# A change to a kernel

A Trainium2 kernel in Tile. Each change is traced through the code before it is run; then its result is given, and at the end why.

## The inputs

From the reference program:

~~~python
kernel_name = 'mk_perceiver_d1_seqx_r4_4cc269'
~~~

The reference program's inputs, by name, type and shape:

~~~text
x: float32 [8, 64, 512]
ctx_2048: float32 [8, 1601, 512]
L0_xattn_ln_w: float32 [512]
L0_xattn_ln_b: float32 [512]
L0_xattn_wq: float32 [2048, 512]
L0_xattn_wq_scale: float32 []
L0_xattn_q_in_scale: float32 [512]
L0_xattn_wqx: float32 [2048, 512]
L0_xattn_wqx_scale: float32 []
L0_xattn_qx_in_scale: float32 [512]
L0_xattn_wk: float32 [1024, 512]
L0_xattn_wk_scale: float32 []
L0_xattn_k_in_scale: float32 [512]
L0_xattn_wv: float32 [1024, 512]
L0_xattn_wv_scale: float32 []
L0_xattn_v_in_scale: float32 [512]
L0_xattn_w_kv_x: float32 [2048, 512]
L0_xattn_qln_w: float32 [128]
L0_xattn_qln_b: float32 [128]
L0_xattn_kln_w: float32 [128]
L0_xattn_kln_b: float32 [128]
L0_xattn_qxln_w: float32 [128]
L0_xattn_qxln_b: float32 [128]
L0_xattn_kxln_w: float32 [128]
L0_xattn_kxln_b: float32 [128]
L0_xattn_wproj: float32 [512, 4096]
L0_xattn_proj_w_scale: float32 []
L0_xattn_proj_in_scale: float32 []
L0_xattn_proj_smooth: float32 [4096]
L0_attn_w_qkv: float32 [512, 8192]
L0_attn_w_z: float32 [512, 4096]
L0_attn_w_b: float32 [512, 32]
L0_attn_w_a: float32 [512, 32]
L0_attn_conv_w: float32 [8192, 4]
L0_attn_dt_bias: float32 [32]
L0_attn_a_log: float32 [32]
L0_attn_norm_w: float32 [128]
L0_attn_w_out: float32 [4096, 512]
L0_ffn_gate_w: float32 [8, 512]
L0_ffn_w1: float32 [8, 1024, 512]
L0_ffn_w2: float32 [8, 512, 1024]
L0_ffn_w3: float32 [8, 1024, 512]
~~~

## The kernel

This version passes the check below. Parts that the changes do not touch are left out, as marked.

~~~python
import math
from contextlib import ExitStack
import concourse.bass as bass
import concourse.tile as tile
from concourse import mybir
from concourse.masks import make_identity
F32 = mybir.dt.float32
F16 = mybir.dt.float16
BF = mybir.dt.bfloat16
U16 = mybir.dt.uint16
AF = mybir.ActivationFunctionType
ALU = mybir.AluOpType
AX = mybir.AxisListType
PSUM = bass.MemoryType.PSUM
DRAM = bass.MemoryType.DRAM
B, S, H, G, D, SC = 8, 64, 512, 8, 128, 1601
NTOK = B * S
TCH = [(t, min(128, SC - t)) for t in range(0, SC, 128)]
NT = len(TCH)
KBLK = [(0, 404), (404, 404), (808, 404), (1212, 389)]
SCP = NT * 128
ISQ = 1.0 / math.sqrt(D)
WS = 64.0
PSC = 1024.0
class Kern:
    CAP = 192
    def __init__(self, nc, tc, I, out, dbg=None):
        self.nc, self.tc, self.I, self.out, self.dbg = nc, tc, I, out, dbg or {}
        self.uid = 0
    def t(self, pool, shape, dt, tag, bufs=None):
        self.uid += 1
        kw = {} if bufs is None else {"bufs": bufs}
        return pool.tile(shape, dt, tag=tag, name=f"{tag}_{self.uid}", **kw)
    def dump(self, name, ap, where=None):
        if name in self.dbg:
            d = self.dbg[name]
            self.nc.sync.dma_start(d if where is None else d[where], ap)
    def rsqrt(self, pool, src, shape, tag):
        o = self.t(pool, shape, F32, tag)
        n = 1
        for s in shape[1:]:
            n *= s
        if len(shape) == 2:
            e = self.mhalf[: shape[0], :n]
        else:
            e = self.mhalf[: shape[0], :n].rearrange("p (a b) -> p a b", a=shape[1])
        self.nc.gpsimd.tensor_tensor(o, src, e, ALU.pow)
        return o
    def consts(self, pool):
        nc = self.nc
        self.ident = self.t(pool, [128, 128], F32, "ident")
        make_identity(nc, self.ident)
        self.mhalf = self.t(pool, [128, 64], F32, "mhalf")
        nc.gpsimd.memset(self.mhalf, -0.5)
        self.ones = self.t(pool, [128, 1], F16, "ones16")
        nc.gpsimd.memset(self.ones, 1.0)
    def col(self, pool, name, n, tag):
        t = self.t(pool, [128, n], F32, tag)
        self.nc.scalar.dma_start(t, self.I[name])
        return t
    def bc(self, pool, name, n, tag):
        t = self.t(pool, [128, n], F32, tag)
        self.nc.scalar.dma_start(t, self.I[name].broadcast_to([128, n]))
        return t
    def layer_stats(self, sp, x, n, eps, tag, bias_scale=1.0):
        nc = self.nc
        st = self.t(sp, [128, n, 6], F32, tag + "st")
        mv = self.t(sp, [128, n, 2], F32, tag + "mv")
        for c in range(n):
            nc.vector.bn_stats(st[:, c, :], x[:, c, :])
        for c in range(n):
            nc.vector.bn_aggr(mv[:, c, :], st[:, c, :])
        ve = self.t(sp, [128, n], F32, tag + "ve")
        nc.vector.tensor_scalar(ve, mv[:, :, 1], 1.0, eps, ALU.mult, ALU.add)
        rs = self.rsqrt(sp, ve, [128, n], tag + "rs")
        return mv, rs
    def normalize(self, out, x, mv, rs, n):
        for c in range(n):
            self.nc.vector.tensor_scalar(
                out[:, c, :], x[:, c, :], mv[:, c, 0:1], rs[:, c : c + 1], ALU.subtract, ALU.mult
            )
    def fp8(self, pool, y, out, shape, tag):
        nc = self.nc
        nc.vector.tensor_scalar(y, y, -448.0, None, ALU.max)
        e = self.t(pool, shape, BF, tag + "e", bufs=1)
        nc.vector.tensor_scalar(e.bitcast(U16), y.bitcast(U16), 0x7F80, None, ALU.bitwise_and)
        m = self.t(pool, shape, F32, tag + "m", bufs=1)
        nc.vector.tensor_scalar(m, e, 2.0**-6, 1.5 * 2.0**20, ALU.max, ALU.mult)
        s = self.t(pool, shape, F32, tag + "s", bufs=1)
        nc.vector.tensor_tensor(s, y, m, ALU.add)
        nc.gpsimd.tensor_tensor(out, s, m, ALU.subtract)
    def phase_x(self):
        nc, tc, I = self.nc, self.tc, self.I
        GP = 2
        f2 = lambda x: x.rearrange("p a b -> p (a b)")
        with ExitStack() as c:
            P = lambda n, b, **k: c.enter_context(tc.tile_pool(name=n, bufs=b, **k))
            one, sm, wk, cx = P("xone", 1), P("xsm", 3), P("xwk", 2), P("xcx", 2)
            pk, psc, po = P("xpk", 2, space=PSUM), P("xpsc", 2, space=PSUM), P("xpo", 2, space=PSUM)
            pv, px = P("xpv", 1, space=PSUM), P("xpx", 1, space=PSUM)
            names = ("qx", "q", "k", "v")
            lw, lb = self.col(one, "L0_xattn_ln_w", 4, "lw"), self.col(one, "L0_xattn_ln_b", 4, "lb")
            isc = {n: self.col(one, f"L0_xattn_{n}_in_scale", 4, "isc" + n) for n in names}
            wsc = {n: self.bc(one, f"L0_xattn_w{n}_scale", 1, "wsc" + n) for n in names}
            lnw = {n: self.col(one, f"L0_xattn_{n}ln_w", 1, "lnw" + n) for n in ("qx", "q", "k", "kx")}
            lnb = {n: self.col(one, f"L0_xattn_{n}ln_b", 1, "lnb" + n) for n in ("qx", "q", "k", "kx")}
            rsm = self.col(one, "L0_xattn_proj_smooth", 32, "rsm")
            nc.vector.reciprocal(rsm, rsm)
            nc.vector.tensor_scalar(rsm, rsm, 1.0 / (PSC * WS), None, ALU.mult)
            kw, kb = lnw["kx"], lnb["kx"]
            kb2 = [self.t(one, [128, 1], F16, f"kb{i}") for i in range(2)]
            nc.scalar.copy(kb2[0], kb)
            nc.vector.tensor_tensor(kb2[1], kb, kb2[0], ALU.subtract)
            def split_kv(j):
                for ic in range(4):
                    st = self.t(wk, [128, 8, 128], F32, "s")
                    nc.sync.dma_start(
                        f2(st), I["L0_xattn_w_kv_x"][ic * 128 : (ic + 1) * 128, j * 1024 : (j + 1) * 1024]
                    )
                    if j == 0:
                        m = self.t(sm, [128, 8], F32, "wm")
                        nc.vector.tensor_reduce(m, st, AX.X, ALU.add)
                        nc.vector.tensor_scalar(m, m, 1.0 / 128, None, ALU.mult)
                        nc.vector.tensor_tensor(st, st, m.unsqueeze(2).broadcast_to([128, 8, 128]), ALU.subtract)
                    hl = [self.t(wk, [128, 8, 128], F16, f"P{i}", bufs=1) for i in range(2)]
                    nc.scalar.activation(hl[0], st, AF.Copy, scale=WS)
                    nc.vector.scalar_tensor_tensor(out=hl[1], in0=st, scalar=WS, in1=hl[0], op0=ALU.mult, op1=ALU.subtract)
                    for i in range(2):
                        nc.sync.dma_start(self.kvD[j, :, :, i, ic, :].rearrange("g p d -> p g d"), hl[i])
            def load_kv(j, g):
                w = self.t(cx, [128, 2, 4, 128], F16, "wkx" if j == 0 else "wvx")
                nc.sync.dma_start(w, self.kvD[j, g])
                return w
            xc = [self.t(wk, [128, 2, 512], F32, f"pT{i}") for i in range(2)]
            for k in range(4):
                nc.sync.dma_start(xc[k // 2][:, k % 2, :], I["x"][k * 128 : (k + 1) * 128, :])
            for _ in range(2):
                for i in range(2):
                    mv, rs = self.layer_stats(sm, xc[i], 2, 1e-5, "la")
                    self.normalize(xc[i], xc[i], mv, rs, 2)
            hT = [self.t(wk, [128, 2, 512], F32, f"pT{i}") for i in range(2)]
            for ic in range(4):
                p = self.t(po, [128, 4, 128], F32, "po")
                for k in range(4):
                    nc.tensor.transpose(p[:, k, :], xc[k // 2][:, k % 2, ic * 128 : (ic + 1) * 128], self.ident)
                nc.scalar.activation(
                    hT[ic // 2][:, ic % 2, :], f2(p), AF.Identity, scale=lw[:, ic : ic + 1], bias=lb[:, ic : ic + 1]
                )
            def quantize(name):
                rsc = self.t(sm, [128, 4], F32, "rsc")
                nc.vector.reciprocal(rsc, isc[name])
                xq = self.t(one, [128, 4, 512], F16, "xq" + name)
                for ic in range(4):
                    for o in (slice(0, 256), slice(256, 512)):
                        y = self.t(wk, [128, 256], BF, "ybf", bufs=1)
                        nc.vector.tensor_scalar(
                            y, hT[ic // 2][:, ic % 2, o], rsc[:, ic : ic + 1], 448.0, ALU.mult, ALU.min
                        )
                        self.fp8(wk, y, xq[:, ic, o], [128, 256], "fo")
                return xq
            def norm_heads(p, name, n, q):
                st, mv = self.t(sm, [128, 4, 6], F32, "lst"), self.t(sm, [128, 4, 2], F32, "lmv")
                for a in range(n):
                    nc.vector.bn_stats(st[:, a, :], p[:, a, :])
                for a in range(n):
                    nc.vector.bn_aggr(mv[:, a, :], st[:, a, :])
                ve, nm = self.t(sm, [128, 4], F32, "lve"), self.t(sm, [128, 4], F32, "lnm")
                for a, w in ((slice(0, n), wsc[name]),) if name != "qk" else ((slice(0, 2), wsc["q"]), (slice(2, 3), wsc["k"])):
                    nc.vector.tensor_scalar(ve[:, a], mv[:, a, 1], w, w, ALU.mult, ALU.mult)
                nc.vector.tensor_scalar(ve[:, :n], ve[:, :n], 1e-5, None, ALU.add)
                rs = self.rsqrt(sm, ve[:, :n], [128, n], "lrs")
                for a, w in ((slice(0, n), wsc[name]),) if name != "qk" else ((slice(0, 2), wsc["q"]), (slice(2, 3), wsc["k"])):
                    nc.vector.tensor_scalar(rs[:, a], rs[:, a], w, None, ALU.mult)
                nc.vector.scalar_tensor_tensor(out=nm[:, :n], in0=mv[:, :n, 0], scalar=-1.0, in1=rs, op0=ALU.mult, op1=ALU.mult)
                for a in range(n):
                    nc.scalar.activation(q[:, a, :], p[:, a, :], AF.Identity, scale=rs[:, a : a + 1], bias=nm[:, a : a + 1])
            def parts(w, l, wst, s):
                nc.scalar.activation(w, wst, AF.Identity, scale=s)
                nc.vector.scalar_tensor_tensor(out=l, in0=wst, scalar=s, in1=w, op0=ALU.mult, op1=ALU.subtract)
            def queries(ob, xq):
                W = [self.t(wk, [128, 4, 512], F16, f"w{i}", bufs=1) for i in range(2)]
                for o in (slice(0, 256), slice(256, 512)):
                    wst = self.t(wk, [128, 4, 256], F32, "wst", bufs=1)
                    nc.sync.dma_start(
                        wst, I["L0_xattn_wqx"][:, ob * 512 + o.start : ob * 512 + o.stop].rearrange("(c p) o -> p c o", p=128)
                    )
                    for ic in range(4):
                        parts(W[0][:, ic, o], W[1][:, ic, o], wst[:, ic, :], isc["qx"][:, ic : ic + 1])
                for k in range(4):
                    p = self.t(psc, [128, 4, 128], F32, "psc")
                    for ic in range(4):
                        for j in range(2):
                            nc.tensor.matmul(
                                f2(p), xq[:, ic, k * 128 : (k + 1) * 128], W[j][:, ic, :],
                                start=(ic == 0 and j == 0), stop=(ic == 3 and j == 1),
                            )
                    q = self.t(wk, [128, 4, 128], F32, "pT1")
                    norm_heads(p, "qx", 4, q)
                    p2 = self.t(po, [128, 4, 128], F32, "po")
                    for a in range(4):
                        nc.tensor.transpose(p2[:, a, :], q[:, a, :], self.ident)
                    n32 = self.t(wk, [128, 2, 4, 64], F32, "oT0")
                    nc.scalar.activation(
                        n32, p2.rearrange("p a (b s) -> p b a s", b=2), AF.Identity, scale=lnw["qx"], bias=lnb["qx"]
                    )
                    st = [self.t(wk, [128, 2, 4, 64], F16, f"sqk{i}", bufs=1) for i in range(2)]
                    nc.scalar.copy(st[0], n32)
                    nc.gpsimd.tensor_tensor(st[1], n32, st[0], ALU.subtract)
                    for i in range(2):
                        nc.sync.dma_start(
                            self.qxD[2 * k : 2 * k + 2, i, :, ob * 4 : ob * 4 + 4, :].rearrange("b d h s -> d b h s"), st[i]
                        )
            xq, GW = {}, {}
            def group_weights(g):
                W = [self.t(wk, [128, 4, 512], F16, f"w{i}", bufs=1) for i in range(2)]
                for n, o, m in (("q", 0, 256), ("k", 256, 128), ("v", 384, 128)):
                    wst = self.t(wk, [128, 4, 256], F32, "wst", bufs=1)
                    nc.sync.dma_start(
                        wst[:, :, :m], I[f"L0_xattn_w{n}"][:, g * m : (g + 1) * m].rearrange("(c p) o -> p c o", p=128)
                    )
                    for ic in range(4):
                        parts(W[0][:, ic, o : o + m], W[1][:, ic, o : o + m], wst[:, ic, :m], isc[n][:, ic : ic + 1])
                GW[g] = W
# ... lines 224 to 228 left out
            def attend(g, k):
                W = GW[g]
                p = self.t(px, [128, 4, 128], F32, "px")
                for n, o, m in (("q", 0, 2), ("k", 2, 1), ("v", 3, 1)):
                    for ic in range(4):
                        for j in range(2):
                            nc.tensor.matmul(
                                f2(p[:, o : o + m, :]), xq[n][:, ic, k * 128 : (k + 1) * 128], W[j][:, ic, o * 128 : (o + m) * 128],
                                start=(ic == 0 and j == 0), stop=(ic == 3 and j == 1),
                            )
                v = [self.t(wk, [128, 128], F16, f"sv{i}", bufs=1) for i in range(2)]
                nc.scalar.activation(v[0], p[:, 3, :], AF.Identity, scale=vsc)
                nc.vector.scalar_tensor_tensor(out=v[1], in0=p[:, 3, :], scalar=vsc, in1=v[0], op0=ALU.mult, op1=ALU.subtract)
                q = self.t(wk, [128, 3, 128], F32, "sq32", bufs=1)
                norm_heads(p, "qk", 3, q)
                yield
                p = self.t(px, [128, 3, 128], F32, "px")
                for a in range(3):
                    nc.tensor.transpose(p[:, a, :], q[:, a, :], self.ident)
                n32 = self.t(wk, [128, 3, 128], F32, "sq32", bufs=1)
                nc.scalar.activation(n32[:, 0:2, :], p[:, 0:2, :], AF.Identity, scale=lnw["q"], bias=lnb["q"])
                nc.scalar.activation(n32[:, 2, :], p[:, 2, :], AF.Identity, scale=lnw["k"], bias=lnb["k"])
# ... lines 251 to 280 left out
                yield
            cT, cN, qx = {}, {}, {}
            def load(b):
                hs, ls = [], []
                for ic in range(4):
                    h, l = self.t(cx, [128, SC], F16, "cTh", bufs=5), self.t(cx, [128, SC], F16, "cTl", bufs=5)
                    for t0, tn in ((0, 401), (401, 400), (801, 400), (1201, 400)):
                        st = self.t(cx, [128, 512], F32, "cst")[:, :tn]
                        ts = slice(t0, t0 + tn)
                        nc.sync.dma_start(st, I["ctxT"][b, ic * 128 : (ic + 1) * 128, ts])
                        nc.scalar.copy(h[:, ts], st)
                        nc.gpsimd.tensor_tensor(l[:, ts], st, h[:, ts], ALU.subtract)
                    hs.append(h)
                    ls.append(l)
                cT[b] = (hs, ls)
            def load_n(b):
                hs, ls = [], []
                for t0, tn in TCH:
                    st = self.t(cx, [128, 512], F32, "cst")
                    nc.sync.dma_start(st[:tn], I["ctx"][b, t0 : t0 + tn, :])
                    h, l = self.t(cx, [128, 512], F16, "cNh", bufs=14), self.t(cx, [128, 512], F16, "cNl", bufs=14)
                    nc.scalar.copy(h[:tn], st[:tn])
                    nc.gpsimd.tensor_tensor(l[:tn], st[:tn], h[:tn], ALU.subtract)
                    hs.append(h)
                    ls.append(l)
                cN[b] = (hs, ls)
            def load_q(b):
                qx[b] = self.t(cx, [128, 2, 16, 64], F16, "qx", bufs=1)
                nc.sync.dma_start(qx[b], self.qxD[b].rearrange("i d h s -> d i h s"))
            st = {}
            def stage_k(n):
                b, g = divmod(n, G)
                kh, kl = self.t(wk, [128, SC], F16, "kh", bufs=3), self.t(wk, [128, SC], F16, "kl", bufs=3)
                sqh, sql = self.t(wk, [128, SCP], F16, "sqh", bufs=1), self.t(wk, [128, SCP], F16, "sql", bufs=1)
                nc.gpsimd.memset(sqh[:, SC:], 0.0)
                nc.gpsimd.memset(sql[:, SC:], 0.0)
                w = load_kv(0, g)
                for t0, tn in KBLK:
                    p = self.t(pk, [128, 512], F32, "pk")[:, :tn]
                    ts = slice(t0, t0 + tn)
                    for ic in range(4):
                        self.mm3(p, [w[:, i, ic, :] for i in range(2)], [z[ic][:, ts] for z in cT[b]], ic == 0, ic == 3)
                    nc.scalar.activation(kh[:, ts], p, AF.Identity, scale=kw)
                    sq = self.t(wk, [128, 404], F32, "sq")[:, :tn]
                    nc.scalar.activation(sq, p, AF.Square, scale=1.0 / 16)
                    nc.vector.scalar_tensor_tensor(
                        out=kl[:, ts], in0=p, scalar=kw, in1=kh[:, ts], op0=ALU.mult, op1=ALU.subtract
                    )
                    nc.gpsimd.tensor_scalar(sqh[:, ts], sq, 1.0, 0.0, ALU.mult, ALU.add)
                    nc.gpsimd.tensor_tensor(sql[:, ts], sq, sqh[:, ts], ALU.subtract)
                st[n] = dict(kh=kh, kl=kl, sqh=sqh, sql=sql)
            def stage_v(n):
# ... lines 333 to 335 left out
                for j in range(NT):
                    for i, q in enumerate((z["sqh"], z["sql"])):
                        nc.tensor.matmul(p[:, j : j + 1], q[:, j * 128 : j * 128 + 128], self.ones, start=i == 0, stop=i == 1)
                q2 = qx[b][:, :, 2 * g : 2 * g + 2, :].rearrange("p i h s -> p i (h s)")
                for i, (a, x) in enumerate(((0, 0), (0, 1), (1, 0))):
                    nc.tensor.matmul(p[:, 15:16], q2[:, a, :], kb2[x], start=i == 0, stop=i == 2)
# ... lines 342 to 346 left out
            def stage_b(n):
                z = st[n]
                p = self.t(pv, [NT, 128], F32, "pv")
                nc.tensor.transpose(p, z["r"], self.ident)
                rr = self.t(sm, [NT, 128], F32, "rr")
                nc.vector.tensor_copy(rr, p)
                nc.sync.dma_start(self.rsD[n].rearrange("o (j p) -> (o j) p", j=NT), rr)
                rb = self.t(wk, [128, SCP], F32, "rb", bufs=1)
                nc.sync.dma_start(rb, self.rsD[n].broadcast_to([128, SCP]))
                z["rb"] = rb
            def stage_s(n):
                b, g = divmod(n, G)
                z = st[n]
                q2 = qx[b][:, :, 2 * g : 2 * g + 2, :].rearrange("p i h s -> p i (h s)")
                s = self.t(wk, [128, SC], F32, "s")
                mx = self.t(sm, [128, 4], F32, "mx")
                for k, (t0, tn) in enumerate(KBLK):
                    p = self.t(psc, [128, 512], F32, "psc")[:, :tn]
                    ts = slice(t0, t0 + tn)
                    for i, (a, x) in enumerate(((0, "kh"), (0, "kl"), (1, "kh"))):
                        nc.tensor.matmul(p, q2[:, a, :], z[x][:, ts], start=i == 0, stop=i == 2)
                    nc.vector.tensor_tensor_reduce(
                        out=s[:, ts], in0=p, in1=z["rb"][:, ts], scale=1.0, scalar=-3e38, op0=ALU.mult, op1=ALU.max,
                        accum_out=mx[:, k : k + 1],
                    )
                m = self.t(sm, [128, 1], F32, "m")
                nc.vector.tensor_reduce(m, mx, AX.X, ALU.max)
                nc.vector.tensor_tensor(m, m, z["cq"], ALU.add)
                nb = self.t(sm, [128, 1], F32, "nb")
                nc.vector.tensor_scalar(nb, m, z["cq"], -ISQ, ALU.subtract, ALU.mult)
                su = self.t(sm, [128, 1], F32, "su")
                nc.scalar.activation(s, s, AF.Exp, bias=nb, scale=ISQ, accum_out=su)
                nc.vector.reciprocal(su, su)
                nc.vector.tensor_scalar(su, su, PSC, None, ALU.mult)
                P2 = [self.t(wk, [128, SCP], F16, f"P{i}", bufs=1) for i in range(2)]
                for x in P2:
                    nc.gpsimd.memset(x[:, SC:], 0.0)
                nc.vector.tensor_scalar(P2[0][:, :SC], s, su, None, ALU.mult)
                nc.vector.scalar_tensor_tensor(
                    out=P2[1][:, :SC], in0=s, scalar=su, in1=P2[0][:, :SC], op0=ALU.mult, op1=ALU.subtract
                )
                gi = n % GP
                if gi == 0:
                    pT[n // GP] = [self.t(wk, [128, NT, GP, 128], F16, f"pT{i}") for i in range(2)]
                for i in range(2):
                    nc.sync.dma_start_transpose(pT[n // GP][i][:, :, gi, :], P2[i])
                del st[n]
            pT = {}
            def stage_o(j):
                b, g0 = divmod(j * GP, G)
                d = pT.pop(j)
                oT = [self.t(wk, [128, 4, GP, 128], F16, f"oT{i}") for i in range(2)]
                w = [load_kv(1, g0 + gi) for gi in range(GP)]
                for ic in range(4):
                    p = self.t(po, [128, GP, 128], F32, "po")
                    cs = slice(ic * 128, ic * 128 + 128)
                    for k, (t0, tn) in enumerate(TCH):
                        self.mm3(p, [z[k][:tn, cs] for z in cN[b]], [z[:tn, k] for z in d], k == 0, k == NT - 1)
                    nc.scalar.copy(oT[0][:, ic], p)
                    nc.vector.tensor_tensor(oT[1][:, ic], p, oT[0][:, ic], ALU.subtract)
                p = self.t(po, [128, GP, 128], F32, "po")
                for gi in range(GP):
                    for ic in range(4):
                        self.mm3(p[:, gi, :], [w[gi][:, i, ic, :] for i in range(2)], [z[:, ic, gi, :] for z in oT], ic == 0, ic == 3)
                self.quant_out(wk, p, 2 * GP, rsm[:, 16 + 2 * g0 : 16 + 2 * g0 + 2 * GP], b, 16 + 2 * g0)
            split_kv(0)
            load(0)
            xqx = quantize("qx")
            for ob in range(4):
                queries(ob, xqx)
            split_kv(1)
            load_n(0)
            for m in ("q", "k", "v"):
                xq[m] = quantize(m)
            NN = B * G
            items = [(g, k) for g in range(G) for k in range(4)]
            todo = []
            for g, k in items:
                todo.append((g, k))
            gen = None
            nsteps, total = 0, 4 * len(items)
            for n in range(NN + 5):
                if n < NN:
                    stage_k(n)
                if n - 1 in range(0, NN, G):
                    load_q((n - 1) // G)
                if 0 <= n - 1 < NN:
                    stage_v(n - 1)
                if n % G == 2 and n // G + 1 < B:
                    load(n // G + 1)
                    load_n(n // G + 1)
                if 0 <= n - 2 < NN:
                    stage_s(n - 2)
                if n >= 4 and (n - 4) % GP == GP - 1:
                    stage_o((n - 4) // GP)
                if 0 <= n - 1 < NN:
                    stage_b(n - 1)
                while n >= 3 and nsteps < total and nsteps < (n - 2) * total / 56:
                    if gen is None:
                        g, k = todo.pop(0)
                        if k == 0:
                            group_weights(g)
                        gen = attend(g, k)
                    next(gen, None)
                    nsteps += 1
                    if nsteps % 4 == 0:
                        next(gen, None)
                        gen = None
    def quant_out(self, pool, po, nh, rsm, b, h0):
        nc = self.nc
        y32 = self.t(pool, [128, 4, 64], F32, "y32", bufs=1)
        pv = po.rearrange("p a (h s) -> p a h s", s=64)
        r = rsm.unsqueeze(1).broadcast_to([128, 2, 2]) if nh == 2 else rsm.rearrange("p (a h) -> p a h", a=2)
        nc.vector.tensor_tensor(
            y32.rearrange("p (a h) s -> p a h s", a=2), pv, r.unsqueeze(3).broadcast_to([128, 2, 2, 64]), ALU.mult
        )
        y = self.t(pool, [128, 4, 64], BF, "ybf", bufs=1)
        nc.vector.tensor_scalar(y, y32, 448.0, None, ALU.min)
        cq = self.t(pool, [128, 4, 64], F16, "cq")
        self.fp8(pool, y, cq, [128, 4, 64], "fo")
        if nh == 2:
            self.nc.sync.dma_start(self.cqD[:, b : b + 2, h0 : h0 + 2, :], cq.rearrange("p (b h) s -> p b h s", b=2))
        else:
            nc.sync.dma_start(self.cqD[:, b, h0 : h0 + nh, :], cq)
    def wblock(self, pool, src, scale, tag="wb", tagw=None, stb=1):
        nc = self.nc
        st = self.t(pool, [128, 4, 512], F32, tag + "s", bufs=stb)
        nc.sync.dma_start(st, src.rearrange("(c p) o -> p c o", p=128))
        tagw = tagw or tag
        h, l = self.t(pool, [128, 4, 512], F16, tagw + "h"), self.t(pool, [128, 4, 512], F16, tagw + "l")
        nc.scalar.activation(h, st, AF.Copy if isinstance(scale, float) else AF.Identity, scale=scale)
        nc.vector.scalar_tensor_tensor(out=l, in0=st, scalar=scale, in1=h, op0=ALU.mult, op1=ALU.subtract)
        return h, l
    def split(self, hi, lo, src, scale=1.0, eng=None):
        nc = self.nc
        if scale == 1.0:
            nc.scalar.copy(hi, src)
            (eng or nc.vector).tensor_tensor(lo, src, hi, ALU.subtract)
        else:
            nc.scalar.activation(hi, src, AF.Copy, scale=scale)
            (eng or nc.vector).scalar_tensor_tensor(out=lo, in0=src, scalar=scale, in1=hi, op0=ALU.mult, op1=ALU.subtract)
    def mm3(self, p, A, Bm, first=True, last=True):
        for n, (a, b) in enumerate(((0, 0), (0, 1), (1, 0))):
            self.nc.tensor.matmul(p, A[a], Bm[b], start=first and n == 0, stop=last and n == 2)
    def ln_T(self, sm, one, pt, x, tag, keep=None, htag=None):
        mv, rs = self.layer_stats(sm, x, 4, 1e-5, tag)
        h = self.t(one, [128, 4, 512], F32, htag or tag + "h", bufs=1)
        self.normalize(h, x, mv, rs, 4)
        hT = [self.t(keep or one, [128, 4, 512], F16, f"{tag}T{i}") for i in range(2)]
        for ic in range(4):
            p = self.t(pt, [128, 4, 128], F32, "pt")
            for k in range(4):
                self.nc.tensor.transpose(p[:, k, :], h[:, k, ic * 128 : (ic + 1) * 128], self.ident)
            self.split(hT[0][:, ic, :], hT[1][:, ic, :], p.rearrange("p a b -> p (a b)"))
        return hT
    def phase_proj(self, x1):
        nc, I = self.nc, self.I
        with ExitStack() as c:
            P = lambda n, b, **k: c.enter_context(self.tc.tile_pool(name=n, bufs=b, **k))
            one, w, ps = P("pjone", 1), P("pjw", 2), P("pjps", 4, space=PSUM)
            cq = self.t(one, [128, 32, 512], F16, "cqs")
            for b in range(B):
                (nc.sync if b % 2 else nc.scalar).dma_start(cq[:, :, b * 64 : (b + 1) * 64], self.cqD[:, b])
            x = self.t(one, [128, 4, 512], F32, "x")
            nc.scalar.dma_start(x, I["x"].rearrange("(k p) d -> p k d", p=128))
# ... lines 512 to 517 left out
            for blk in range(8):
                W = self.wblock(w, I["L0_xattn_wproj"][blk * 512 : (blk + 1) * 512, :], 1.0)
                for j in range(4):
                    hd = blk * 4 + j
                    for k in range(4):
                        for i in range(2):
                            nc.tensor.matmul(
                                acc[k], cq[:, hd, k * 128 : k * 128 + 128], W[i][:, j, :],
                                start=hd == 0 and i == 0, stop=hd == 31 and i == 1,
                            )
            for k in range(4):
# ... lines 529 to 532 left out
    def phase_g(self, x1):
        nc, tc, I = self.nc, self.tc, self.I
        CK, CQ, CV, CT = 256.0, 4096.0, 64.0, 64.0
        CM = CQ / CK
        CR = 16.0
        CO = 64.0
        f2 = lambda x: x.rearrange("p a b -> p (a b)")
        with ExitStack() as c:
            P = lambda n, b, **k: c.enter_context(tc.tile_pool(name=n, bufs=b, **k))
# ... lines 542 to 571 left out
            W0 = self.wblock(w, I["L0_attn_w_qkv"][:, 2048:2560], WS)
            hT = self.ln_T(sm, wk, pt, x1, "gl", one, htag="dc")
            wab = self.t(wk, [128, 4, 64], F32, "gz")
            nc.sync.dma_start(wab[:, :, 0:32], I["L0_attn_w_a"].rearrange("(c p) o -> p c o", p=128))
# ... lines 576 to 579 left out
            for k in range(4):
                for ic in range(4):
                    ks = slice(k * 128, k * 128 + 128)
                    self.mm3(pab[:, k, :], [h[:, ic, ks] for h in hT], [w[:, ic, :] for w in wab2], ic == 0, ic == 3)
            T4 = lambda pool, tag, b=None: self.t(pool, [128, 4, 32], F32, tag, b)
            bc4 = lambda x: x.unsqueeze(1).broadcast_to([128, 4, 32])
# ... lines 586 to 591 left out
            nc.vector.tensor_scalar(beta, th, 0.5, 0.5, ALU.mult, ALU.add)
            nc.vector.scalar_tensor_tensor(out=na, in0=a, scalar=-1.0, in1=a, op0=ALU.mult, op1=ALU.min)
            nc.scalar.activation(na, na, AF.Exp)
            nc.scalar.activation(na, na, AF.Ln, bias=1.0)
# ... lines 596 to 615 left out
            def chunk(W, j, ch):
                p = self.t(pl, [128, 8, 64], F32, "pl")
                js = slice(j * 128, j * 128 + 128)
                for ic in range(4):
                    self.mm3(p.rearrange("p b t -> p (b t)"), [x[:, ic, js] for x in W], [h[:, ic, :] for h in hT], ic == 0, ic == 3)
                ac = self.t(wk, [128, 8, 64], F32, "ac", bufs=3)
                nc.scalar.activation(ac, p, AF.Identity, scale=cw[:, ch, 3:4])
# ... lines 623 to 630 left out
            def a_kq(q):
                z = G4[q]
                z["kq"] = [self.t(wk, [128, 4, 2, 512], F16, f"kq{i}", bufs=1) for i in range(2)]
                for y, (kind, cs) in enumerate((("k", CK), ("q", CQ))):
                    W = W0
                    if q + y > 0:
                        W = self.wblock(w, I["L0_attn_w_qkv"][:, (4 - 4 * y + q) * 512 : (5 - 4 * y + q) * 512], WS)
# ... lines 638 to 651 left out
                    if kind == "k":
# ... lines 653 to 661 left out
                        nc.vector.tensor_scalar(z["sr"], z["sr"], CR / (CT * CM), None, ALU.mult)
                    else:
                        z["ef"] = self.t(sm, [128, 4, 4], F32, "ef")
                        nc.vector.tensor_scalar(z["ef"], ss, 1e-6 * D * (CR * CV / CO) ** 2, None, ALU.mult)
            def a_v(q):
                z = G4[q]
                z["vb"] = []
                for hb in range(2):
                    W = self.wblock(w, I["L0_attn_w_qkv"][:, (8 + 2 * q + hb) * 512 : (9 + 2 * q + hb) * 512], WS)
# ... lines 671 to 680 left out
            def a_z(q):
                for hb in range(2):
                    W = self.wblock(w, I["L0_attn_w_z"][:, (2 * q + hb) * 512 : (2 * q + hb + 1) * 512], WS)
                    for k in range(4):
                        p = self.t(pl, [128, 512], F32, "pl")
                        for ic in range(4):
                            self.mm3(p, [h[:, ic, k * 128 : k * 128 + 128] for h in hT], [x[:, ic, :] for x in W], ic == 0, ic == 3)
                        gz = self.t(wk, [128, 512], F32, "gz")
                        nc.scalar.activation(gz, p, AF.Silu, scale=1.0 / WS)
                        nc.sync.dma_start(self.gzD[k, :, (2 * q + hb) * 512 : (2 * q + hb + 1) * 512], gz)
                        yield
# ... lines 692 to 704 left out
            def decay2(q):
                z = G4[q]
                for k in range(4):
                    d = z["dc"][:, k]
                    nc.gpsimd.tensor_tensor(
                        d, d, z["br"][:, k].rearrange("p h v -> p (h v)").unsqueeze(2).broadcast_to([128, 8, 64]), ALU.mult
                    )
            def stage_b(q, k):
                z = G4[q]
                kq = z["kq"]
                p = self.t(pb, [128, 4, 2, 64], F32, "pb")
                for kh in range(4):
                    for b2 in range(2):
                        ts = slice((2 * k + b2) * 64, (2 * k + b2) * 64 + 64)
                        self.mm3(p[b2 * 64 : b2 * 64 + 64, kh], [x[:, kh, 0, ts] for x in kq], [x[:, kh, :, ts] for x in kq])
                d = z["dc"][:, k].rearrange("p (h v) i -> p h v i", v=2)
                S32, M32 = self.t(wk, [128, 8, 64], F32, "S32"), self.t(wk, [128, 8, 64], F32, "M32")
                for y, x in enumerate((S32, M32)):
                    nc.vector.tensor_tensor(
                        x.rearrange("p (h v) i -> p h v i", v=2), p[:, :, y, :].unsqueeze(2).broadcast_to([128, 4, 2, 64]), d, ALU.mult
                    )
                for b2 in range(2):
                    for x in range(2):
                        r0 = b2 * 64 + x * 32
                        n = k * 4 + b2 * 2 + x
                        nc.sync.dma_start(
                            self.sD[q, n * 8 : n * 8 + 8].rearrange("h a i -> a h i"), S32[r0 : r0 + 32, :, x * 32 : x * 32 + 32]
                        )
                S2 = z["S", k] = self.t(wk, [128, 2, 8, 64], F16, "S2", bufs=5)
                M2 = z["M", k] = self.t(wk, [128, 2, 8, 64], F16, "M2", bufs=5)
                self.split(S2[:, 0], S2[:, 1], S32, CT)
                self.split(M2[:, 0], M2[:, 1], M32, 1.0, nc.gpsimd)
                if q == 1 and k == 1:
                    self.dump("S32", S32)
                    self.dump("M32", M32)
            def stage_c(q):
                SM = self.t(wk, [128, 32, 32], F32, "SM", bufs=1)
                nc.sync.dma_start(SM, self.sD[q])
                eng = nc.gpsimd
                X = self.t(wk, [128, 32, 32], F32, "X", bufs=1)
# ... lines 745 to 763 left out
            def stage_d(q, k):
                z = G4[q]
                n = q * 4 + k
                T, R = Tt[n % 2], Rb[n % 2]
                S2, M2 = z["S", k], z["M", k]
                U = self.t(wk, [128, 2, 8, 32], F16, "U")
# ... lines 770 to 821 left out
                for hb in range(2):
                    p = self.t(*((pl, [128, 4, 128], F32, "pl") if q == 3 else (pm, [128, 4, 128], F32, "pm")))
                    po.append(p)
                    vb = z["vb"][hb]
# ... lines 826 to 858 left out
            def w_out(q):
                G4[q]["wo"] = [
                    self.wblock(w, I["L0_attn_w_out"][(2 * q + i) * 512 : (2 * q + i + 1) * 512, :], nw, "wb", tagw="wo")
                    for i in range(2)
                ]
            def weave(*seqs):
                seqs = [list(s) for s in seqs]
                pos = [0] * len(seqs)
                while True:
                    best = None
                    for i, s in enumerate(seqs):
# ... lines 870 to 877 left out
            def steps(gen, n):
                return [lambda: next(gen, None)] * n
            def pipe(q):
                gens = [stage_d(q, k) for k in range(4)]
                out = []
                lag = 1 if q == 3 else 2
                for s in range(5 + lag * 3):
                    for k in range(4):
                        if 0 <= s - lag * k < 5:
                            out.append(lambda g=gens[k]: next(g, None))
                return out
# ... lines 889 to 891 left out
            for q in range(5):
# ... lines 893 to 905 left out
                if q < 4:
                    weave(steps(a_v(q), 9), steps(a_kq(q + 1), 9) if q < 3 else [])
                if q < 3:
                    decay2(q + 1)
            self.dump("x2", x1)
    def phase_m(self, x2):
        nc, tc, I = self.nc, self.tc, self.I
        E, CAP, FAR = 8, self.CAP, 10000
        CT = [(t, min(128, CAP - t)) for t in range(0, CAP, 128)]
        with ExitStack() as c:
            P = lambda n, b, **k: c.enter_context(tc.tile_pool(name=n, bufs=b, **k))
            keep = P("mkeep", 1)
            ov = self.t(keep, [128, 4, 8], F32, "ov")
            cnt = self.t(keep, [1, 1], mybir.dt.int32, "cnt")
            hT = [self.t(keep, [128, 4, 512], F16, f"mlT{i}") for i in range(2)]
            with ExitStack() as c2:
                self.experts(c2, x2, keep, hT, ov, cnt, CAP, CT, FAR)
            for k in range(4):
                nc.sync.dma_start(self.out[k * 128 : (k + 1) * 128, :], x2[:, k, :])
            most = nc.values_load(cnt, min_val=0, max_val=NTOK)
            with tc.If(most > CAP):
                with ExitStack() as c2:
                    self.dense(c2, x2, hT, ov)
                for k in range(4):
                    nc.sync.dma_start(self.out[k * 128 : (k + 1) * 128, :], x2[:, k, :])
    def experts(self, c, x2, keep, hT, ov, cnt, CAP, CT, FAR):
        nc, tc, I = self.nc, self.tc, self.I
        E = 8
        f2 = lambda x: x.rearrange("p a b -> p (a b)")
        P = lambda n, b, **k: c.enter_context(tc.tile_pool(name=n, bufs=b, **k))
        one, sm, w, wk = P("mone", 1), P("msm", 2), P("mw", 3), P("mwk", 2)
        pa, py, pt = P("mpa", 2, space=PSUM), P("mpy", 2, space=PSUM), P("mpt", 2, space=PSUM)
        def weights(e):
            r = {}
            for n in ("w1", "w3"):
                r[n] = [self.wblock(w, I["L0_ffn_" + n][e, :, fb * 512 : (fb + 1) * 512], WS, "wb", n, 3) for fb in range(2)]
            r["w2"] = [self.wblock(w, I["L0_ffn_w2"][e, fb * 512 : (fb + 1) * 512, :], WS, "wb", "w2", 3) for fb in range(2)]
            return r
        W = {0: weights(0)}
# ... lines 945 to 950 left out
        for ic in range(4):
            p = self.t(pt, [128, 4, 128], F32, "pt")
            for k in range(4):
                nc.tensor.transpose(p[:, k, :], h[:, k, ic * 128 : (ic + 1) * 128], self.ident)
            self.split(hT[0][:, ic, :], hT[1][:, ic, :], f2(p))
        gw = self.t(one, [128, 4, 8], F32, "gw")
        nc.sync.dma_start(gw, I["L0_ffn_gate_w"].rearrange("(c p) e -> p c e", p=128))
# ... lines 958 to 971 left out
        for k in range(4):
            for ic in range(4):
                self.mm3(p[:, k, :], [x[:, ic, k * 128 : k * 128 + 128] for x in hT], [g[:, ic, :] for g in gw2], ic == 0, ic == 3)
        pr = self.t(one, [128, 4, 8], F32, "pr")
        t4 = lambda tag: self.t(one, [128, 4], F32, tag)
# ... lines 977 to 1009 left out
        for k in range(4):
            for j in range(k + 1):
                nc.tensor.matmul(pp[:, k, :], tri if j == k else on, ms[:, j, :], start=j == 0, stop=j == k)
        slot = self.t(one, [128, 4, 8], F32, "slot")
        nc.vector.scalar_tensor_tensor(out=slot, in0=ms, scalar=-float(FAR), in1=pp, op0=ALU.mult, op1=ALU.add)
# ... lines 1015 to 1021 left out
        OT = self.t(one, [128, E, 8, 128], F16, "OT")
        Y = [self.t(one, [128, E, len(CT), 512], F16, f"Y{i}") for i in range(2)]
        def gather(e):
            O = self.t(wk, [128, 4, 256], F16, "O")
# ... lines 1026 to 1048 left out
        for e in range(E):
# ... lines 1050 to 1052 left out
            for f in range(0, 8, 2):
# ... lines 1054 to 1063 left out
                self.split(hh[0][:, f : f + 2, :], hh[1][:, f : f + 2, :], s32, 1.0, nc.gpsimd)
                if f == 0 and e + 1 < E:
                    W[e + 1] = weights(e + 1)
                if f == 2 and e + 1 < E:
                    g = gather(e + 1)
            for j, (c0, cn) in enumerate(CT):
                p = self.t(py, [128, 512], F32, "py")
                for f in range(8):
                    self.mm3(p[:cn], [x[:, f, c0 : c0 + cn] for x in hh], [x[:, f % 4, :] for x in We["w2"][f // 4]], f == 0, f == 7)
                yh, yl = Y[0][:cn, e, j, :], Y[1][:cn, e, j, :]
                s = ws[:cn, j : j + 1]
                nc.scalar.activation(yh, p[:cn], AF.Identity, scale=s)
                nc.vector.scalar_tensor_tensor(out=yl, in0=p[:cn], scalar=s, in1=yh, op0=ALU.mult, op1=ALU.subtract)
        for k in range(4):
            p = self.t(py, [128, 512], F32, "py")
            n = 0
            for e in range(E):
                for j, (c0, cn) in enumerate(CT):
                    for i in range(2):
                        nc.tensor.matmul(
                            p, OT[:cn, e, 2 * k + j, :], Y[i][:cn, e, j, :], start=n == 0, stop=n == 2 * E * len(CT) - 1
                        )
                        n += 1
            nc.vector.scalar_tensor_tensor(out=x2[:, k, :], in0=p, scalar=1.0 / WS, in1=x2[:, k, :], op0=ALU.mult, op1=ALU.add)
    def dense(self, c, x2, hT, ov):
        nc, tc, I = self.nc, self.tc, self.I
        P = lambda n, b, **k: c.enter_context(tc.tile_pool(name=n, bufs=b, **k))
        w, wk = P("dw", 2), P("dwk", 2)
        pa, py = P("dpa", 2, space=PSUM), P("dpy", 2, space=PSUM)
        nc.vector.tensor_scalar(ov, ov, 1.0 / WS, None, ALU.mult)
        for e in range(8):
            hh = [self.t(wk, [128, 8, 512], F16, f"hh{i}") for i in range(2)]
            for fb in range(2):
                W1 = self.wblock(w, I["L0_ffn_w1"][e, :, fb * 512 : (fb + 1) * 512], WS, "wa")
                W3 = self.wblock(w, I["L0_ffn_w3"][e, :, fb * 512 : (fb + 1) * 512], WS, "wc")
                for j in range(4):
                    js = slice(j * 128, j * 128 + 128)
                    pp = []
                    for n, W in ((0, W1), (1, W3)):
                        p = self.t(pa, [128, 512], F32, f"pa{n}")
                        for ic in range(4):
                            self.mm3(p, [x[:, ic, js] for x in W], [h[:, ic, :] for h in hT], ic == 0, ic == 3)
                        pp.append(p)
                    s32 = self.t(wk, [128, 512], F32, "s32")
                    nc.scalar.activation(s32, pp[0], AF.Silu, scale=1.0 / WS)
                    nc.vector.tensor_tensor(s32, s32, pp[1], ALU.mult)
                    self.split(hh[0][:, fb * 4 + j, :], hh[1][:, fb * 4 + j, :], s32)
            W2 = [self.wblock(w, I["L0_ffn_w2"][e, fb * 512 : (fb + 1) * 512, :], WS, "wd") for fb in range(2)]
            for k in range(4):
                p = self.t(py, [128, 512], F32, "py")
                for f in range(8):
                    self.mm3(
                        p, [x[:, f, k * 128 : k * 128 + 128] for x in hh], [x[:, f % 4, :] for x in W2[f // 4]], f == 0, f == 7
                    )
                nc.vector.scalar_tensor_tensor(
                    out=x2[:, k, :], in0=p, scalar=ov[:, k, e : e + 1], in1=x2[:, k, :], op0=ALU.mult, op1=ALU.add
                )
def build(nc, tc, I, out, dbg=None, phases="x0 x1 pj gd mo"):
    k = Kern(nc, tc, I, out, dbg)
    with ExitStack() as c:
        top = c.enter_context(tc.tile_pool(name="const", bufs=1))
        dr = c.enter_context(tc.tile_pool(name="dram", bufs=1, space=DRAM))
        k.consts(top)
        k.qxD = k.t(dr, [8, 2, 128, 16, 64], F16, "qxD")
        k.cqD = k.t(dr, [128, 8, 32, 64], F16, "cqD")
        k.kvD = k.t(dr, [2, G, 128, 2, 4, 128], F16, "kvD")
        k.rsD = k.t(dr, [B * G, 1, SCP], F32, "rsD")
        k.grD = k.t(dr, [4, 2, 1, 4, 8, 64], F32, "grD")
        k.gzD = k.t(dr, [4, 128, 4096], F32, "gzD")
        k.sD = k.t(dr, [4, 128, 32, 32], F32, "sD")
        k.xD = k.t(dr, [4, 2, 16, 2, 8, 1024], F16, "xD")
        if "x1" in phases:
            k.phase_x()
        if "qxD" in k.dbg:
            nc.sync.dma_start(k.dbg["qxD"], k.qxD)
            nc.sync.dma_start(k.dbg["cqD"], k.cqD if "x1" in phases else k.cqD[:, :, :16, :])
        res = c.enter_context(tc.tile_pool(name="res", bufs=1))
        x1 = k.t(res, [128, 4, 512], F32, "x1")
        if "pj" in phases:
            k.phase_proj(x1)
        elif "x1in" in I:
            nc.sync.dma_start(x1, I["x1in"].rearrange("(k p) d -> p k d", p=128))
        if "gd" in phases:
            k.phase_g(x1)
        if "mo" in phases:
            k.phase_m(x1)
def layout(inp):
    import numpy as np
    a = {n: np.asarray(v) for n, v in inp.items()}
    r = {}
    r["x"] = a["x"].reshape(512, 512)
    r["ctx"] = a["ctx_2048"]
    r["ctxT"] = a["ctx_2048"].transpose(0, 2, 1)
    X = "L0_xattn_"
    for n in ("ln_w", "ln_b"):
        r[X + n] = a[X + n].reshape(4, 128).T
    for n in ("q", "qx", "k", "v"):
        r[f"{X}w{n}"] = a[f"{X}w{n}"].T
        r[f"{X}w{n}_scale"] = a[f"{X}w{n}_scale"].reshape(1, 1)
        r[f"{X}{n}_in_scale"] = a[f"{X}{n}_in_scale"].reshape(4, 128).T
    for n in ("q", "qx", "k", "kx"):
        for s in "wb":
            r[f"{X}{n}ln_{s}"] = a[f"{X}{n}ln_{s}"].reshape(128, 1)
    r[X + "w_kv_x"] = a[X + "w_kv_x"].T
    r[X + "wproj"] = a[X + "wproj"].T
    r[X + "proj_smooth"] = a[X + "proj_smooth"].reshape(32, 128).T
    for n in ("proj_w_scale", "proj_in_scale"):
        r[X + n] = a[X + n].reshape(1, 1)
    A = "L0_attn_"
    for n in ("w_qkv", "w_z", "w_b", "w_a", "w_out"):
        r[A + n] = a[A + n]
    r[A + "conv_w"] = a[A + "conv_w"].reshape(64, 128, 4).transpose(1, 0, 2)
    for n in ("dt_bias", "a_log"):
        r[A + n] = a[A + n].reshape(1, -1)
    r[A + "norm_w"] = a[A + "norm_w"].reshape(128, 1)
    r["L0_ffn_gate_w"] = a["L0_ffn_gate_w"].T
    for n in ("w1", "w2", "w3"):
        r["L0_ffn_" + n] = a["L0_ffn_" + n].transpose(0, 2, 1)
    return {n: np.ascontiguousarray(v) for n, v in r.items()}
def kernel(**inputs):
    import numpy as np
    import concourse.bacc as bacc
    from concourse.bass_utils import run_bass_kernel_spmd
    arrays = layout(inputs)
    nc = bacc.Bacc("TRN2", target_bir_lowering=False, num_devices=1)
    I = {
        n: nc.dram_tensor(f"in_{n}", a.shape, mybir.dt.from_np(a.dtype), kind="ExternalInput").ap()
        for n, a in arrays.items()
    }
    out = nc.dram_tensor("out", (NTOK, H), F32, kind="ExternalOutput").ap()
# ... lines 1194 to 1198 left out
~~~

## The check

Each version is built for the chip and then run in the instruction-level simulator with its race detector on. The run must end, and the outputs must be finite and agree with the reference within bounds. A version can fail by a data race, a semaphore race, a deadlock, NaN or inf, wrong values, a read of memory that it has not written, or a refusal by the build. The simulator fills memory that was never written with NaN and refuses most reads of bytes that still belong to an earlier tile. Tile gives a tile its slot at its first write; tiles of one tag take their slots in the order in which the code first writes them, while other ready work may be reordered; a deadlock over slots is found when the kernel is built. The race detector takes semaphore waits and drains, with what follows from them, as order. Queue order serves between TensorE's matmuls and transposes, except in the row-tile case below; on another engine it does not order a compute instruction's write after an earlier compute instruction's read, whatever the distance. It also counts as data races, when nothing orders them, two engines on one PSUM bank and 32-partition quadrant, reads included; two matmuls from different row tiles of one tiling mode into one bank and quadrant; and two Pool instructions in which different Q7 cores both read or both write the same 16 partitions, the cores being counted from each operand's start partition. A wait on an engine's compute instruction covers its earlier compute instructions. Most reads of SBUF or PSUM bytes last written under another tensor's name are refused, padding included.

## Change 1, to the kernel above

~~~diff
--- before.py
+++ after.py
@@ -146,16 +146,18 @@
                 nc.scalar.activation(
                     hT[ic // 2][:, ic % 2, :], f2(p), AF.Identity, scale=lw[:, ic : ic + 1], bias=lb[:, ic : ic + 1]
                 )
-            def quantize(name):
+                nc.sync.dma_start(self.hTD[:, ic, :], hT[ic // 2][:, ic % 2, :])
+            def quantize(name, src=None):
                 rsc = self.t(sm, [128, 4], F32, "rsc")
                 nc.vector.reciprocal(rsc, isc[name])
                 xq = self.t(one, [128, 4, 512], F16, "xq" + name)
                 for ic in range(4):
+                    h = src[ic // 2][:, ic % 2, :] if src else self.t(cx, [128, 512], F32, "cst")
+                    if not src:
+                        nc.sync.dma_start(h, self.hTD[:, ic, :])
                     for o in (slice(0, 256), slice(256, 512)):
                         y = self.t(wk, [128, 256], BF, "ybf", bufs=1)
-                        nc.vector.tensor_scalar(
-                            y, hT[ic // 2][:, ic % 2, o], rsc[:, ic : ic + 1], 448.0, ALU.mult, ALU.min
-                        )
+                        nc.vector.tensor_scalar(y, h[:, o], rsc[:, ic : ic + 1], 448.0, ALU.mult, ALU.min)
                         self.fp8(wk, y, xq[:, ic, o], [128, 256], "fo")
                 return xq
             def norm_heads(p, name, n, q):
@@ -411,13 +413,11 @@
                 self.quant_out(wk, p, 2 * GP, rsm[:, 16 + 2 * g0 : 16 + 2 * g0 + 2 * GP], b, 16 + 2 * g0)
             split_kv(0)
             load(0)
-            xqx = quantize("qx")
+            xqx = quantize("qx", hT)
             for ob in range(4):
                 queries(ob, xqx)
             split_kv(1)
             load_n(0)
-            for m in ("q", "k", "v"):
-                xq[m] = quantize(m)
             NN = B * G
             items = [(g, k) for g in range(G) for k in range(4)]
             todo = []
@@ -441,7 +441,10 @@
                     stage_o((n - 4) // GP)
                 if 0 <= n - 1 < NN:
                     stage_b(n - 1)
-                while n >= 3 and nsteps < total and nsteps < (n - 2) * total / 56:
+                if n == 3:
+                    for m in ("q", "k", "v"):
+                        xq[m] = quantize(m)
+                while n >= 4 and nsteps < total and nsteps < (n - 3) * total / 55:
                     if gen is None:
                         g, k = todo.pop(0)
                         if k == 0:
@@ -1127,6 +1130,7 @@
         k.qxD = k.t(dr, [8, 2, 128, 16, 64], F16, "qxD")
         k.cqD = k.t(dr, [128, 8, 32, 64], F16, "cqD")
         k.kvD = k.t(dr, [2, G, 128, 2, 4, 128], F16, "kvD")
+        k.hTD = k.t(dr, [128, 4, 512], F32, "hTD")
         k.rsD = k.t(dr, [B * G, 1, SCP], F32, "rsD")
         k.grD = k.t(dr, [4, 2, 1, 4, 8, 64], F32, "grD")
         k.gzD = k.t(dr, [4, 128, 4096], F32, "gzD")
~~~

### Trace

1. The diff, hunk by hunk.
 - The hT loop gains a DMA from `hT[ic // 2][:, ic % 2, :]` into `self.hTD[:, ic, :]`, on the sync queue, once per ic.
 - `quantize` gains `src`. Without it, each ic takes a tile of tag `cst` (pool `cx`, 2 slots, [128, 512] F32) and loads it from hTD. The `tensor_scalar` then reads `h[:, o]`.
 - `quantize("qx", hT)` keeps the on-chip source. The loop for q, k, v before the main loop is removed.
 - In the main loop, `if n == 3:` runs the three quantizations after `stage_b(2)`. The attend pacing becomes `n >= 4` and `(n - 3) * total / 55`.
 - `k.hTD` is a DRAM tile [128, 4, 512] F32.

2. hTD bytes. Could a part be read before it is written? The store stands inside `for ic in range(4)`, so ic 0..3 write all four [128, 512] slabs of one tile under one name. The reads use the same slices, and Tile tracks the DRAM tile as it does kvD. Shapes match at [128, 512]; both sides are F32, so there is no cast on the HWDGE queue. This closes on the store loop.

3. Operands of the new read. `h` is either a slice of hT or a whole `cst` tile, and `h[:, o]` is [128, 256]. The output y is BF in SBUF and the scalar is `rsc[:, ic : ic + 1]`. Here VectorE reads SBUF only. The DMA fills all 512 columns, so both halves are written before they are read. No fault here.

4. Pacing. total = 4 * 32 = 128. At n = 4 the bound is 128/55 = 2.33, so 3 steps run. At n = 30 it is 62.8. At n = 58 it is 55 * 128 / 55 = 128, so all steps are done; the loop runs to n = 68. Every item finishes, as before, and `xq` is filled in Python at n = 3 before the first `attend` at n = 4. The schedule of trips closes.

5. Early hT life. hT uses `pT0`/`pT1` (2 slots each). It was held through `queries` for the later quantizations; now it ends after the "qx" reads and the four stores. That only eases `q` of tag `pT1` in `queries`. No fault here.

6. The order of first writes in tag `cst`. Code order is `load(0)`, `load_n(0)`, then at n = 2 (`n % G == 2`) `load(1)` and `load_n(1)`, then at n = 3 the twelve tiles of `quantize`. Question: when can the first `quantize` tile get a slot? It follows 16 tiles of `load(1)` and 13 of `load_n(1)` in the same tag, and only two slots exist. So every `cst` tile of `load_n(1)` must have its slot, and all but at most one must be released, before it.

7. What releases those tiles. In `load_n`, each `st` is read by `nc.scalar.copy(h[:tn], st[:tn])` and by the Pool subtract, whose outputs have tags `cNh` and `cNl`, bufs=14. NT is 13 (1601 tokens in blocks of 128). `load_n(0)` holds 13 slots, so `load_n(1)` gets one free slot for its first block. The second needs the release of `cN[0]`'s first tile. That tile is read by every `stage_o(j)` with b = 0, that is j = 0, 1, 2, 3 (`divmod(j * GP, G)` with GP = 2, G = 8), and in each for all four ic. The last read is in `stage_o(3)`, ic = 3, issued at n = 11.
 So the first `quantize("q")` load waits for `stage_o(3)`'s context matmuls. `load(1)` waits likewise: `cTh` has 5 slots and 4 are held until `stage_k(7)` reads `cT[0]`; that alone would be only a delay.

8. Does `stage_o(3)` wait for `quantize`? `quantize` takes y from tag `ybf` in `wk`, bufs=1, first written by the `tensor_scalar` that reads h. `quant_out(wk, ...)`, called from `stage_o`, takes `ybf` from the same pool with bufs=1, and `fp8(..., "fo")` shares `foe`, `fom` and `fos`. In code order `stage_o(0)` comes at n = 5, after n = 3. Its `ybf` tile is therefore first written after all 24 `ybf` tiles of the three quantizations, whose first waits for the `cst` load.

9. Could the four `stage_o` calls get their `cN` reads done with `quant_out` stalled? Tag `po` has 2 PSUM slots.
 - `stage_o(0)`: four ic tiles pass, then the final p. Its product into `y32` (bufs=1) runs and frees p. `nc.vector.tensor_scalar(y, y32, 448.0, ...)` stalls on `ybf`, so `y32` stays held.
 - `stage_o(1)`: four ic tiles pass, and the final p is written. Its `y32` has no slot, so p keeps one `po` slot.
 - `stage_o(2)`: ic tiles pass through the other slot, then the final p takes it. Its `y32` also waits.
 - `stage_o(3)`: its first `po` tile at ic = 0 has no slot, as both are held.
 Its context matmuls therefore never run, and the `cN[0]` tiles are not released.

10. The cycle in full: `quantize("q")` `cst` load, waits on `load_n(1)` `cst` tiles, which wait on `cNh` slots, which wait on `stage_o(3)` matmuls, which wait on `po`, held by `stage_o(1)` and `stage_o(2)` outputs, which wait on `y32`, held until `stage_o(0)`'s `ybf`, which comes after `quantize("q")`. Reordering of ready work does not help, as every link is a slot or first-write order within a tag. In the kernel before the change the quantizations read hT and stood before `load(1)`, so the cycle lacked its first link. The left-out lines of `attend` can add users of tags but cannot remove any link named here.

11. Remaining places. hTD adds 8 KiB of DRAM per row and no SBUF tag grows: `cst` keeps its size. No new engine pair meets in PSUM. Nothing else is found.

12. Weighing. The slot cycle of step 10 holds on every schedule and is met when the kernel is built, before any value or race could matter. The forecast is a deadlock.

Verdict before the run: it deadlocks (chance of passing: 4 in 100).

### Result

The version deadlocked.

~~~text
DeadlockException: Deadlock detected!
Tile wst_1095_4743 (needed by I-4744, InstDMACopy from kernel.py::220) is waiting for a slot of tag 'wst' of pool 'xwk' (bufs=1); all of that tag's slots are held by wst_1094_4733.
Tile w0_1092_4731 (needed by I-4735, InstActivation from kernel.py::180) is waiting for a slot of tag 'w0' of pool 'xwk' (bufs=1); all of that tag's slots are held by w0_686_2498.
Tile cNh_457_1773 (needed by I-1775, InstTensorCopy from kernel.py::304) is waiting for a slot of tag 'cNh' of pool 'xcx' (bufs=14); all of that tag's slots are held by cNh_340_1284, cNh_343_1290, cNh_346_1296, cNh_349_1302, cNh_352_1308, cNh_355_1314, cNh_358_1320, cNh_361_1326, cNh_364_1332, cNh_367_1338, cNh_370_1344, cNh_373_1350, cNh_376_1356, cNh_454_1767.
Tile cst_462_1783 (needed by I-1784, InstDMACopy from kernel.py::302) is waiting for a slot of tag 'cst' of pool 'xcx' (bufs=2); all of that tag's slots are held by cst_456_1771, cst_459_1777.
Tile qx_1441_6882 (needed by I-6883, InstDMACopy from kernel.py::311) is waiting for a slot of tag 'qx' of pool 'xcx' (bufs=1); all of that tag's slots are held by qx_937_4014.
Tile wvx_1240_5624 (needed by I-5625, InstDMACopy from kernel.py::132) is waiting for a slot of tag 'wvx' of pool 'xcx' (bufs=2); all of that tag's slots are held by wvx_1136_4975, wvx_1137_4977.
Tile po_1138_4979 (needed by I-4980, InstMatmult from kernel.py::493) is waiting for a slot of tag 'po' of pool 'xpo' (bufs=2); all of that tag's slots are held by po_850_3600, po_961_4265.
Tile P0_1236_5614 (needed by I-5616, InstMemset from kernel.py::385) is waiting for a slot of tag 'P0' of pool 'xwk' (bufs=1); all of that tag's slots are held by P0_1188_5381.
Tile P1_1237_5615 (needed by I-5617, InstMemset from kernel.py::385) is waiting for a slot of tag 'P1' of pool 'xwk' (bufs=1); all of that tag's slots are held by P1_1189_5382.
[cut]
~~~

## Trying a fix

Step 10 found this fault. `cst_462` is `load_n(1)`'s fourth block; `cNh_457`, its second, meets thirteen tiles of `load_n(0)` plus `cNh_454`. `po_1138`, of `stage_o(3)`, waits behind `po_850` and `po_961`. The quantizations' `cst` tiles must come before batch 1's loads.

~~~diff
--- before.py
+++ after.py
@@ -442,5 +442,5 @@
                 if 0 <= n - 1 < NN:
                     stage_b(n - 1)
-                if n == 3:
+                if n == 1:
                     for m in ("q", "k", "v"):
                         xq[m] = quantize(m)
~~~

At `n == 1` the twelve `cst` tiles follow only `load(0)` and `load_n(0)`, whose 13 blocks fit the 14 `cNh` slots. They precede `load(1)`, and all `ybf` tiles precede `stage_o(0)`, so the cycle loses its first link. No tag grows and the attend pacing stays. The open risk is a second fault in the left-out lines of `attend` or in the hTD round trip, which this deadlock kept from running; both look sound. Chance of passing: 88 in 100.

The patched version passed the check.

The pass confirms that the round trip through hTD, the new pacing and the quantizations at `n == 1` work together, though the patched version was not run on a chip. It does not show each part to be safe alone. The patch cures the fault by order of first writes and adds no wait of its own. It gives up two trips of the deferral. Placing the quantizations before batch 1's loads is one cure and not the only possible one: a tag of its own for `h` would also cut the first link, if SBUF had room for it, but that was not tried. The code shows no like place left to mend.

## Why change 1 failed

The rule is in the check's description: tiles of one tag are first written in the order of the code, so a later tile cannot take a slot ahead of an earlier one that is blocked. Before the change the quantizations read hT directly and took no `cst` tile. Their `ybf` tiles stood ahead of `stage_o`'s in code order both before and after the change, but only with the change did they wait for a `cst` slot.

On a chip. The build stops while the instructions are being ordered, so no program exists and nothing reaches a chip.

The trace in hindsight. Steps 6 to 10 decided it, and they hold. The message confirms that `cst`, `cNh` and `po` are full; the wait of the `quantize` loads themselves and the `ybf` and `y32` links are not in its printed part and rest on the code. The left-out lines of `attend` were not needed, either for the cycle or for the repair, which moves the quantizations ahead of the batch 1 loads in code order.

To carry over. When work is moved later and given a tile of a shared tag, check which earlier users of that tag wait on consumers that themselves need this work's output or scratch tiles.
